# A change to a kernel

A Trainium2 kernel in raw Bass. Each change is traced through the code before it is run; then its result is given, and at the end why.

## The inputs

From the reference program:

~~~python
kernel_name = 'mk_prb_d1_jaxref_r8_8be2cf'
~~~

The reference program's inputs, by name, type and shape:

~~~text
L0_attn_x: float32 [16, 256, 128]
L0_attn_W_kv: float32 [128, 32]
L0_attn_g_kv: float32 [32]
L0_attn_W_kdec: float32 [32, 128]
L0_attn_W_vdec: float32 [32, 128]
L0_attn_W_q: float32 [128, 64]
L0_attn_W_qdec: float32 [64, 128]
L0_attn_W_krope: float32 [128, 512]
L0_attn_W_qrope: float32 [64, 512]
L0_attn_W_o: float32 [128, 128]
L0_ffn_Wg: float32 [128, 8]
L0_ffn_W1: float32 [8, 128, 512]
L0_ffn_b1: float32 [8, 512]
L0_ffn_W2: float32 [8, 512, 128]
L0_ffn_b2: float32 [8, 128]
L0_ffn_Ws1: float32 [128, 512]
L0_ffn_bs1: float32 [512]
L0_ffn_Ws2: float32 [512, 128]
L0_ffn_bs2: float32 [128]
~~~

## The kernel

This version passes the check below. Parts that the changes do not touch are left out, as marked.

~~~python
import math
from contextlib import ExitStack
import concourse.bass as bass
from concourse import mybir
F32 = mybir.dt.float32
F32R = mybir.dt.float32r
BF16 = mybir.dt.bfloat16
I32 = mybir.dt.int32
U32 = mybir.dt.uint32
ALU = mybir.AluOpType
ACT = mybir.ActivationFunctionType
AX = mybir.AxisListType
P = 128
B, T, C = 16, 256, 128
NT = T // P
TILES = B * NT
H, DC, DR = 16, 8, 32
D = DC + DR
HD = H * DC
RKV, RQ = 32, 64
E, F = 8, 512
FC = F // P
NE = E + 1
SCALE = float(D) ** -0.5
NEG = -1.0e30
KQ = 3 * D
KK = KQ + 2
GH = H // 2
PG = 4
VW = 32
V_SLOTS, P_SLOTS = 3, 8
SMW = RKV + RQ + E
LN_EPS, RMS_EPS, TOP_EPS = 1e-5, 1e-6, 1e-9
SMALL_STEPS = 13
INIT = 1 + 1 + 1 + 2
HEADS_OF = (range(0, 6), range(6, 11), range(11, 16))
TG = H // 3 + 1
HP = 3 * TG
STEPS = H
SHIFT = 6
MAX_AT = 10
ORDERS = (("q", 0), ("q", 1), ("k", 0), ("k", 1))
PROJ_AT = {4: 0, 7: 1, 10: 2, 13: 3}
PIECE_AT = {5: (0, 0), 6: (0, 1), 8: (1, 0), 9: (1, 1), 11: (2, 0), 12: (2, 1), 14: (3, 0), 15: (3, 1)}
ROPED_AT = {7: (2, 0), 10: (2, 1), 13: (2, 2), 0: (1, 3)}
TURNED_AT = {9: (2, 0, 0), 10: (2, 0, 1), 12: (2, 1, 0), 13: (2, 1, 1), 15: (2, 2, 0), 0: (1, 2, 1),
             2: (1, 3, 0), 3: (1, 3, 1)}
NEG_AT = {2: (0, 0), 10: (0, 1)}
MROWS_AT = {3: (0, 0), 11: (0, 1)}
PV_AT = {12: (0, 0), 15: (0, 1), 4: (1, 2), 7: (1, 3)}
READ_AT = {0: (1, 0), 8: (1, 1)}
BACK_AT = {1: (1, 0), 9: (1, 1)}
NORMED_AT = {2: (1, 0), 10: (1, 1)}
TURN_STEP, PUT_STEP, WO_STEP, ADD_STEP = 11, 12, 13, 14
NORM_STEP, XN_STEP, XT_STEP, XL_STEP, SM_STEP, SUM_STEP, SMALL_STEP, QK_STEP = 3, 13, 15, 0, 0, 1, 2, 3
BIAS_STEP = 6
ROUTE_AT = {3: 0, 4: 1, 7: 2, 10: 3, 13: 4, 14: 5, 15: 6}
EXP_STEP, POS_STEP = 3, 14
PIECE_STEP = 4
SPLIT_AT = {4: 0, 6: 1}
SCATTER_AT = (3, 5, 7, 10)
PROJ_UNITS = 4 * NT
# ... lines 63 to 75 left out
B_BANKS = 3
UNIT_NO = {}
# ... lines 78 to 82 left out
UNIT_AT = {k: unit for unit, k in UNIT_NO.items()}
FREE_NO = {k: sum(UNIT_AT[i][1][0] in "mt" for i in range(k % B_BANKS, k + 1, B_BANKS)) for k in UNIT_AT}
def bank_of(k):
    return k % B_BANKS
SLOTS = 4 * P
NB = (2 * TILES * P - E) // SLOTS + E
CHUNKS = TILES // 4
PASSES = [("s", 0), ("s", 1)] + [("r", i) for i in range(NB)] + [("s", c) for c in range(2, CHUNKS)]
NP = len(PASSES)
CAP = TILES * P + SLOTS
FULL = 2 * TILES * P // SLOTS
ROWS = E * CAP + (NB - FULL) * SLOTS
FILLS = E + NB - FULL
GT = 8
GROUPS = TILES // GT
SEGS = GROUPS * E
READY = [2 * GT * P * (q + 1) // SLOTS + E - 1 for q in range(GROUPS)]
ADD_AT = {17: ((0, 0),), 18: ((0, 1),), 19: ((1, 0),), 20: ((1, 1),), 21: ((2, 0),), 22: ((2, 1),), 23: ((3, 0),),
          24: ((3, 1),), 25: ((4, 0), (4, 1)), 26: ((5, 0),), 27: ((5, 1),), 28: ((6, 0),), 29: ((6, 1),),
          30: ((7, 0), (7, 1))}
STORE_AT = {19: 0, 21: 1, 27: 2, 28: 3, 29: 4, 30: 5}
TABLE = 2 * GT * E * E // 2
W_TURN = 0
X_AT = (0, 2, 8, 16, 24, 32)
LIST_AT = {(14, 5): 0, (14, 6): 1, (14, 8): 2, (14, 9): 3, (14, 12): 4, (14, 14): 5, (15, 11): 7, (15, 13): 8,
           (15, 15): 9, (16, 3): 10, (16, 5): 6}
def at_least(eng, sem, value):
    if isinstance(value, int) and value <= 0:
        return
    eng.wait_ge(sem, value)
def known(b, last=B - 1):
    return 0 <= b <= last
class Chain:
    def __init__(self, eng, sem, b, per_batch):
        self.eng, self.sem, self.b, self.per, self.n = eng, sem, b, per_batch, 0
    def add(self, ins):
        self.n += 1
        ins.then_inc(self.sem, 1)
        return self.n
    def need(self, n=None):
        self.eng.wait_ge(self.sem, self.b * self.per + (self.n if n is None else n))
def build(nc, x, W_kv, g_kv, W_kdec, W_vdec, W_q, W_qdec, W_krope, W_qrope, W_o,
# ... lines 125 to 127 left out
    parts_d = nc.dram_tensor("xn_parts", (P, 2, B * T), F32R).ap()
    rows_d = nc.dram_tensor("expert_rows", (ROWS, C), F32).ap()
    outs_d = nc.dram_tensor("expert_outs", (NB * SLOTS, C), F32).ap()
    w_d = nc.dram_tensor("weight_parts", (NE, P, 2, 2 * F), F32R).ap()
    with ExitStack() as ctx:
        def sb(name, shape, dt):
            return ctx.enter_context(nc.sbuf_tensor(name, shape, dt))
        def sem(name):
            return ctx.enter_context(nc.semaphore(name))
# ... lines 137 to 154 left out
        QK = sb("QK", [P, 2, 2, H, T], F32R)
# ... lines 156 to 190 left out
        two = sb("two", [P, GT, 2], F32)
# ... lines 192 to 204 left out
        before = sb("before", [P, P], BF16)
# ... lines 206 to 228 left out
        ws1, ws2 = (low_flat[:, n * 2 * F:(n + 1) * 2 * F] for n in range(2))
        aparts = QK[:, 0, :, :, :].rearrange("p a h t -> p (a h t)")[:, 0:2 * 2 * FC * SLOTS]\
            .rearrange("p (n a c t) -> p n a c t", n=2, a=2, c=FC)
        gy = QK[:, 1, :, :, :].rearrange("p a h t -> p (a h t)").bitcast(F32)\
            .rearrange("p (t k c) -> p t k c", t=TILES, k=2)
        vflat = vaug[:, :, :, :, :].rearrange("p n j h c -> p (n j h c)")
# ... lines 235 to 238 left out
        banks = [ctx.enter_context(nc.psum_tensor(f"bank{i}", [P, 512], F32)) for i in range(8)]
        B_PS, ST_PS, PV_PS = (banks[2], banks[3], banks[7]), banks[4:6], banks[6]
        N_X = len(X_AT) - 1
# ... lines 242 to 261 left out
        s_ms = sem("mean_square_ready")
        s_rs = sem("mean_square_inverted")
        s_xh = sem("xn_high_ready")
        s_xl = sem("xn_low_ready")
# ... lines 266 to 277 left out
        s_rk = {s: [sem(f"heads_{s}{i}_stacked") for i in range(3)] for s in "qk"}
        s_ones = sem("ones_rows_set")
        s_nm = sem("negative_max_ready")
        s_mT = sem("max_rows_ready")
# ... lines 282 to 330 left out
        WB_LOADS = 4
        def run_turns(body):
            for b in range(-3, B + 1):
                body(b, b % 2)
        def group_at(b):
            return (b - 1) // 4 if b >= 1 and b % 4 == 1 and b < B else None
        def weights_at(b):
            return b - W_TURN if 0 <= b - W_TURN < NE else None
        def first_of(m):
            kind, i = PASSES[m]
            return wb1[i % 2] if kind == "r" else ws1
        def second_of(m):
            kind, i = PASSES[m]
            return wb2[i % 2] if kind == "r" else ws2
        def is_routed(m):
            return 0 <= m < NP and PASSES[m][0] == "r"
        def is_shared(m):
            return 0 <= m < NP and PASSES[m][0] == "s"
        def stored_before(b, par):
            return 8 * (b - par)
        def scores_of(b, s):
            return (b, s - SHIFT) if s >= SHIFT else (b - 1, s - SHIFT + H)
        def scattered_at(b, s):
            if 2 <= b < 14 and s in SCATTER_AT:
                return (b - 2) // 4, ((b - 2) % 4 * len(SCATTER_AT) + SCATTER_AT.index(s),)
            if b in (14, 15) and s % 2 == 0:
                return GROUPS - 1, ((b - 14) * 8 + s // 2,)
            return None, ()
        def raw_no(beta, order, half):
            return 8 * beta + 2 * order + half
        def side_of(order):
            return ORDERS[order][0]
        @block.sync
        def _(sp):
            sp.dma_start(xres[:, 0:X_AT[1], :], x_d[:, 0:X_AT[1], :]).then_inc(s_x[0], 16)
            sp.dma_start(raw_sm[:, 0:RKV], W_kv).then_inc(s_wm, 16)
            sp.dma_start(raw_sm[:, RKV:RKV + RQ], W_q).then_inc(s_wm, 16)
            sp.dma_start(raw_sm[:, RKV + RQ:SMW], Wg).then_inc(s_wm, 16)
            sp.dma_start(raw_kr, W_krope).then_inc(s_wk, 16)
            for dst, src in ((raw_kv[:, 0:HD], W_kdec), (raw_kv[:, HD:2 * HD], W_vdec), (g_rep, g_kv.rearrange("(r a) -> r a", a=1))):
                rows, cols = src.shape
                sp.dma_start(dst, src.unsqueeze(0).to_broadcast([3, rows, cols])).then_inc(s_wk, 16)
            rope_v = rope.rearrange("(j p) c -> p j c", p=P)
            sp.dma_start(cosx[:, :, :], rope_v[:, :, 0:D]).then_inc(s_wr, 16)
            sp.dma_start(sins[:, :, :], rope_v[:, :, D:D + DR]).then_inc(s_wr, 16)
            sp.dma_start(wo[:, :], W_o).then_inc(s_wr, 16)
            for n in range(1, N_X):
                at = slice(X_AT[n], X_AT[n + 1])
                sp.dma_start(xres[:, at, :], x_d[:, at, :]).then_inc(s_x[n], 16)
            sp.dma_start(braw[0:E * FC, :], b1.rearrange("e (c p) -> (e c) p", p=P)).then_inc(s_wb, 16)
            sp.dma_start(braw[E * FC:NE * FC, :], bs1.rearrange("(c p) -> c p", p=P)).then_inc(s_wb, 16)
            sp.dma_start(braw[NE * FC:NE * FC + E, :], b2).then_inc(s_wb, 16)
            sp.dma_start(braw[NE * FC + E:NE * FC + NE, :], bs2.rearrange("(a h) -> a h", a=1)).then_inc(s_wb, 16)
            def load_raw(e):
                w1_src = W1[e] if e < E else Ws1
                w2_src = W2[e] if e < E else Ws2
                at_least(sp, s_wlo, 2 * e)
                sp.dma_start(w_raw[:, 0:F], w1_src).then_inc(s_wl, 16)
                sp.dma_start(w_raw[:, F:2 * F].rearrange("p (c h) -> p c h", c=FC),
                             w2_src.rearrange("(c p) h -> p c h", p=P)).then_inc(s_wl, 16)
            load_raw(0)
            def restack(beta, side, i):
                n, heads = "qk".index(side), HEADS_OF[i]
                if i == 0:
                    k = UNIT_NO[beta, ("t", 2 * n + 1, 1)]
                    sp.wait_ge(s_bfree[bank_of(k)], FREE_NO[k])
                at_least(sp, s_st, (beta - 2) * H + heads[-1] + 1)
                for row, part in enumerate((hs, hs, ls) if side == "q" else (hs, ls, hs)):
                    sp.dma_start(QK[row * D:(row + 1) * D, beta % 2, n, heads[0]:heads[-1] + 1, :].bitcast(F32),
                                 part[i * D:(i + 1) * D, n, 0:len(heads), :].bitcast(F32)).then_inc(s_rk[side][i], 16)
            def turn(b, par):
                if known(b + 2):
                    sp.wait_ge(s_xh, b + 3)
                    sp.wait_ge(s_xl, b + 3)
                    sp.dma_start(parts_d[:, :, (b + 2) * T:(b + 3) * T].bitcast(F32),
                                 xhl[:, par, :, :].bitcast(F32)).then_inc(s_xst[par], 16)
                if known(b + 1):
                    if b == -1:
                        sp.wait_ge(s_ones, 1)
                    restack(b + 1, "k", 0)
                    restack(b + 1, "q", 2)
                    restack(b + 1, "k", 1)
                    restack(b + 1, "k", 2)
                e = weights_at(b)
                if e is not None:
                    sp.wait_ge(s_whi, 2 * (e + 1))
                    sp.wait_ge(s_wlo, 2 * (e + 1))
                    for part in range(2):
                        sp.dma_start(w_d[e, :, part, :].bitcast(F32), w_split[part][:, :].bitcast(F32)).then_inc(s_wst, 16)
                    if e + 1 < NE:
                        load_raw(e + 1)
                if known(b + 2):
                    for i in range(2):
                        restack(b + 2, "q", i)
            run_turns(turn)
            for i in range(2):
                sp.wait_ge(s_xst[i], 8 * B)
            sp.wait_ge(s_wst, 2 * 16 * NE)
            for side in "qk":
                for i in range(3):
                    sp.wait_ge(s_rk[side][i], 16 * 3 * B)
            sp.wait_ge(s_pfill, B * PROJ_UNITS)
            sp.dma_start(ws1.bitcast(F32), w_d[E, :, 0, :].bitcast(F32)).then_inc(s_ws, 16)
            sp.dma_start(ws2.bitcast(F32), w_d[E, :, 1, :].bitcast(F32)).then_inc(s_ws, 16)
            def load_chunk(m):
                if not is_shared(m):
                    return
                c = PASSES[m][1]
                sp.dma_start(xT[m % 2].bitcast(F32), parts_d[:, :, c * SLOTS:(c + 1) * SLOTS].bitcast(F32)).then_inc(s_xc[c % 2], 16)
            def load_rows(r):
                if r < NB:
                    row = sp.value_load(block_row[0:1, r:r + 1], min_val=0, max_val=ROWS - SLOTS)
                    sp.dma_start(xb[r % 2], rows_d[bass.ds(row, SLOTS), :].rearrange("(p i) c -> p i c", i=4)).then_inc(s_xb[r % 2], 16)
            def load_weights(r, part):
                if r < NB:
                    e = sp.value_load(block_e[0:1, r:r + 1], min_val=0, max_val=E - 1)
                    src = w_d[bass.ds(e, 1), :, part, :].rearrange("a p c -> (a p) c").bitcast(F32)
                    to, landed = ((wb1, s_w1), (wb2, s_w2))[part]
                    sp.dma_start(to[r % 2][:, :].bitcast(F32), src).then_inc(landed[r % 2], 16)
            load_chunk(0)
            load_chunk(1)
            sp.wait_ge(s_free, 1)
            for i in range(FILLS):
                at = sp.value_load(fill_row[0:1, i:i + 1], min_val=0, max_val=ROWS - SLOTS) if i < E else \
                    E * CAP + (i - E) * SLOTS
                sp.dma_start(rows_d[bass.ds(at, SLOTS), :].rearrange("(p i) c -> p i c", i=4),
                             zeros[:, :].unsqueeze(1).to_broadcast([P, 4, C])).then_inc(s_fill, 16)
            for q in range(GROUPS):
                sp.wait_ge(s_sc[q], 16 * 2 * GT)
            sp.wait_ge(s_tab, 1)
            sp.wait_ge(s_fill, 16 * FILLS)
            for r in range(2):
                load_rows(r)
                load_weights(r, 0)
                load_weights(r, 1)
            def after_hidden(m):
                if m < NP:
                    sp.wait_ge(s_l1, (m + 1) * FC)
                    if is_routed(m):
                        load_weights(PASSES[m][1] + 2, 0)
                    load_chunk(m + 2)
            def after_turn(m):
                if is_routed(m):
                    sp.wait_ge(s_xt, PASSES[m][1] + 1)
                    load_rows(PASSES[m][1] + 2)
            def after_out(m):
                if is_routed(m):
                    sp.wait_ge(s_l2, m + 1)
                    load_weights(PASSES[m][1] + 2, 1)
            def store_y(m):
                if is_routed(m):
                    r = PASSES[m][1]
                    sp.wait_ge(s_ye, m + 1)
                    sp.dma_start(outs_d[r * SLOTS:(r + 1) * SLOTS, :].rearrange("(p i) c -> p i c", i=4), yb[r % 2])\
                        .then_inc(s_yst[r % 2], 16)
            def store_chunk(c):
                sp.wait_ge(s_fin, c + 1)
                sp.wait_ge(s_ye, PASSES.index(("s", c)) + 1)
                sp.dma_start(out_d[:, 4 * c:4 * c + 4, :], xres[:, 4 * c:4 * c + 4, :]).then_inc(s_out, 16)
            after_hidden(0)
            for m in range(NP):
                after_turn(m + 2)
                after_hidden(m + 1)
                after_out(m)
                store_y(m - 1)
                if m in STORE_AT:
                    store_chunk(STORE_AT[m])
            for c in range(len(STORE_AT), CHUNKS):
                store_chunk(c)
            sp.wait_ge(s_out, 16 * CHUNKS)
        @block.gpsimd
        def _(pool):
            nc.gpsimd.memset(ident[:, :], 0.0).then_inc(s_const, 1)
            nc.gpsimd.memset(mask_qk[:, :], 0.0).then_inc(s_const, 1)
            nc.gpsimd.memset(tri8[:, :, :], 1.0).then_inc(s_const, 1)
            nc.gpsimd.memset(before[:, :], 1.0).then_inc(s_const, 1)
            nc.gpsimd.memset(every[:, :], 1.0).then_inc(s_const, 1)
            nc.gpsimd.iota(steps_i[:, :], pattern=[[1, SEGS + 1]], base=0, channel_multiplier=0).then_inc(s_const, 1)
            pool.wait_ge(s_const, 6)
            nc.gpsimd.affine_select(out=ident[:, :], in_=ident[:, :], compare_op=ALU.not_equal, fill=1.0,
                                    base=0, pattern=[[-1, P]], channel_multiplier=1).then_inc(s_const, 1)
            nc.gpsimd.affine_select(out=mask_qk[:, :], in_=mask_qk[:, :], compare_op=ALU.is_ge, fill=NEG,
                                    base=0, pattern=[[-1, P]], channel_multiplier=1).then_inc(s_const, 1)
            nc.gpsimd.affine_select(out=tri8[:, :, :], in_=tri8[:, :, :], compare_op=ALU.is_gt, fill=0.0,
                                    base=0, pattern=[[1, E], [-1, E]], channel_multiplier=0).then_inc(s_const, 1)
            nc.gpsimd.affine_select(out=before[:, :], in_=before[:, :], compare_op=ALU.is_gt, fill=0.0,
                                    base=0, pattern=[[1, P]], channel_multiplier=-1).then_inc(s_const, 1)
            nc.gpsimd.memset(mhalf[:, :], -0.5).then_inc(s_pre, 1)
            nc.gpsimd.memset(unit[:, :], 1.0).then_inc(s_pre, 1)
            nc.gpsimd.memset(wsm[:, :].bitcast(F32), 0.0).then_inc(s_pre, 1)
            nc.gpsimd.memset(wqb[:, :, :].bitcast(F32), 0.0).then_inc(s_pre, 1)
            pool.wait_ge(s_pre, 4)
            pool.wait_ge(s_var, 1)
            nc.gpsimd.tensor_tensor(rstd[:, :], rstd[:, :], mhalf[:, :], ALU.pow).then_inc(s_rstd, 1)
            nc.gpsimd.memset(vflat, 0.0).then_inc(s_init, 1)
            pool.wait_ge(s_init, 1)
            nc.gpsimd.memset(vflat.rearrange("p (n c) -> p n c", c=VW)[:, :, DC:DC + 1], 1.0).then_inc(s_init, 1)
            nc.gpsimd.memset(zeros[:, :], 0.0).then_inc(s_init, 1)
            for n in range(2):
                nc.gpsimd.memset(r[n][:, H:HP, :], 0.0).then_inc(s_init, 1)
            pool.wait_ge(s_init, INIT)
            nc.gpsimd.memset(QK[3 * P // 4:KK, :, 1, :, :].bitcast(F32), 1.0).then_inc(s_ones, 1)
            pool.wait_ge(s_ones, 1)
            def add_turned(beta, order):
                n = order % 2
                pool.wait_ge(s_pfree[1], 4 * beta + order + 1)
                if side_of(order) == "q":
                    pool.wait_ge(s_pfree[0], 4 * beta + order + 1)
                nc.gpsimd.tensor_tensor(r[n][:, 0:H, DC:D], r[n][:, 0:H, DC:D], t2[n][:, :, :], ALU.add).then_inc(s_rot, 1)
            def split_weights(e, part):
                raw, high = w_raw[:, part * F:(part + 1) * F], w_split[part][:, 0:F]
                if part == 0:
                    pool.wait_ge(s_wl, 32 * (e + 1))
                    at_least(pool, s_wst, 32 * e)
                nc.gpsimd.tensor_tensor(high, raw, unit[:, 0:1].to_broadcast([P, F]), ALU.mult).then_inc(s_whi, 1)
                pool.wait_ge(s_whi, 2 * e + part + 1)
                nc.gpsimd.tensor_tensor(w_split[part][:, F:2 * F], raw, high, ALU.subtract).then_inc(s_wlo, 1)
            def turn(b, par):
                for s in range(STEPS):
                    if s in ROPED_AT:
                        ahead, order = ROPED_AT[s]
                        if known(b + ahead):
                            add_turned(b + ahead, order)
                    if known(b + 3) and b > -3 and s == NORM_STEP:
                        pool.wait_ge(s_var, b + 4)
                        nc.gpsimd.tensor_tensor(rstd[:, :], rstd[:, :], mhalf[:, :], ALU.pow).then_inc(s_rstd, 1)
                    if known(b + 2) and s == SUM_STEP:
                        pool.wait_ge(s_ms, b + 3)
                        nc.gpsimd.tensor_tensor(rs[:, :], rs[:, :], mhalf[:, :], ALU.pow).then_inc(s_rs, 1)
                    if weights_at(b) is not None and s in SPLIT_AT:
                        split_weights(weights_at(b), SPLIT_AT[s])
                    q, picks = scattered_at(b, s)
                    for pick in picks:
                        t, k = q * GT + pick // 2, pick % 2
                        if pick == 0:
                            pool.wait_ge(s_idx, q + 1)
                        if q == GROUPS - 1:
                            bb, h = scores_of(b, s)
                            pool.wait_ge(s_st, bb * H + h + 1)
                        nc.gpsimd.indirect_dma_start(
                            out=rows_d, out_offset=bass.IndirectOffsetOnAxis(ap=place_of[:, t, k:k + 1], axis=0),
                            in_=xn[:, t, :], in_offset=None).then_inc(s_sc[q], 16)
            run_turns(turn)
            pool.wait_ge(s_pv, H // PG * B)
            pool.wait_ge(s_back, 1)
            for q in range(GROUPS):
                for n in range(2):
                    pool.wait_ge(s_yst[n], 16 * ((READY[q] + 1 - n) // 2))
                for t in range(q * GT, (q + 1) * GT):
                    if q < GROUPS - 1:
                        m = PASSES.index(("r", READY[q] - 1)) + 2 + (t - q * GT) // 2
                        if t % 2 == 0:
                            pool.wait_ge(s_l1, (m + 1) * FC)
                        else:
                            pool.wait_ge(s_l2, m)
                    for k in range(2):
                        nc.gpsimd.indirect_dma_start(
                            out=gy[:, t, k, :], out_offset=None, in_=outs_d[0:READY[q] * SLOTS, :],
                            in_offset=bass.IndirectOffsetOnAxis(ap=out_at[:, t, k:k + 1], axis=0)).then_inc(s_g[t // 4], 16)
        @block.scalar
        def _(sc):
            act_f = nc.scalar.activation
            for dst, src in ((raw_qr, W_qrope), (raw_qd, W_qdec)):
                rows, cols = src.shape
                sc.dma_start(dst[0:2 * rows, :], src.unsqueeze(0).to_broadcast([2, rows, cols])).then_inc(s_wq, 16)
            sc.wait_ge(s_const, 10)
            act_f(identr[:, :], ident[:, :], ACT.Copy).then_inc(s_cast, 1)
            act_f(identb[:, :], ident[:, :], ACT.Copy).then_inc(s_cast, 1)
            def part_heads(beta, order, half):
                side, j = ORDERS[order]
                k, n = UNIT_NO[beta, ("t", order, half)], "qk".index(side)
                ps = B_PS[bank_of(k)][0:KQ, 0:TG // 2 * P].rearrange("p (g t) -> p g t", t=P)
                sc.wait_ge(s_bfill, k + 1)
                for i in range(3):
                    at_least(sc, s_rk[side][i], 16 * 3 * beta)
                act_f(hs[0:KQ, n, half * TG // 2:(half + 1) * TG // 2, j * P:(j + 1) * P], ps,
                      ACT.Copy).then_inc(s_hi, 1)
            def put_max(beta, half):
                k = UNIT_NO[beta, ("n", half)]
                sc.wait_ge(s_bfill, k + 1)
                at_least(sc, s_mrow[half], 16 * beta)
                act_f(mT[:, half, :], B_PS[bank_of(k)][0:2 * GH, 0:T], ACT.Copy).then_inc(s_mT, 1)
                sc.wait_ge(s_mT, 2 * beta + half + 1)
                sc.dma_start(QK[KQ:KK, beta % 2, 0, half * GH:(half + 1) * GH, :].bitcast(F32),
                             mT[:, half, :].bitcast(F32)).then_inc(s_mrow[half], 16)
            def turn(b, par):
                for s in range(STEPS):
                    bb, h = scores_of(b, s)
                    if known(bb):
                        n = bb * H + h
                        sc.wait_ge(s_st, n + 1)
                        at_least(sc, s_pv, n // PG - 1)
                        act_f(prob[:, h % P_SLOTS, :], ST_PS[h % 2][:, P:4 * P], ACT.Exp, scale=SCALE).then_inc(s_exp, 1)
                    if s in READ_AT:
                        back, pair = READ_AT[s]
                        bb = b - back
                        if known(bb):
                            sc.wait_ge(s_pv, 4 * bb + 2 * pair + 2)
                            at_least(sc, s_bk, 2 * bb + pair)
                            act_f(heads_out[:, :], PV_PS[:, :], ACT.Copy).then_inc(s_ev, 1)
                    if s == PUT_STEP and known(b - 1):
                        k = UNIT_NO[b - 1, ("o",)]
                        sc.wait_ge(s_bfill, k + 1)
                        act_f(oT[:, :], B_PS[bank_of(k)][:, 0:T], ACT.Copy).then_inc(s_oT, 1)
                    if b == -2 and s == BIAS_STEP:
                        sc.wait_ge(s_biasT, 1)
                        act_f(bias[:, 0:NE * FC + E], banks[5][:, 0:NE * FC + E], ACT.Copy).then_inc(s_bias, 1)
                        act_f(bias[:, NE * FC + E:], banks[5][:, NE * FC + E:NE * FC + NE], ACT.Copy, scale=0.1)\
                            .then_inc(s_bias, 1)
                    for ahead, what in units_at(s):
                        if known(b + ahead) and what[0] == "t":
                            part_heads(b + ahead, *what[1:])
                        if known(b + ahead) and what[0] == "n":
                            put_max(b + ahead, what[1])
                    if known(b + 2) and s in PROJ_AT and side_of(PROJ_AT[s]) == "k":
                        order = PROJ_AT[s]
                        _, j = ORDERS[order]
                        sc.wait_ge(s_pfill, (b + 2) * PROJ_UNITS + 2 * order + 1)
                        at_least(sc, s_pv, H // PG * (b + 2 - V_SLOTS + 1))
                        if b == -2:
                            sc.wait_ge(s_init, INIT)
                        act_f(vaug[:, (b + 2) % V_SLOTS, j, :, 0:DC],
                              banks[0][:, HD:2 * HD].rearrange("p (h d) -> p h d", h=H), ACT.Copy).then_inc(s_v, 1)
                        sc.wait_ge(s_bfill, UNIT_NO[b + 2, ("t", order - 2, 1)] + 1)
                        act_f(r[j][:, 0:H, 0:DC], banks[0][:, 0:HD].rearrange("p (h d) -> p h d", h=H),
                              ACT.Copy).then_inc(s_pfree[0], 1)
                    if known(b + 3) and s == XT_STEP:
                        sc.wait_ge(s_afill, (b + 3) * 3 + 1)
                        at_least(sc, s_xst[(par + 1) % 2], stored_before(b + 3, (par + 1) % 2))
                        at_least(sc, s_pfill, (b + 2) * PROJ_UNITS)
                        act_f(xhl[:, (par + 1) % 2, 0, :], banks[0][:, 0:T], ACT.Copy).then_inc(s_xh, 1)
                    if known(b + 2) and s == SM_STEP:
                        sc.wait_ge(s_afill, (b + 2) * 3 + 2)
                        at_least(sc, s_small, b + 2)
                        act_f(smt[:, :, :], banks[1][:, :].rearrange("p (j c) -> p j c", j=NT)[:, :, 0:SMW],
                              ACT.Copy).then_inc(s_smh, 1)
                    if known(b + 2) and s == QK_STEP:
                        sc.wait_ge(s_afill, (b + 2) * 3 + 3)
                        at_least(sc, s_pfill, (b + 2) * PROJ_UNITS)
                        act_f(qsT[:, :, :], banks[0][:, 0:T].rearrange("p (j t) -> p j t", j=NT),
                              ACT.Copy).then_inc(s_smT, 1)
                        act_f(ksT[:, :, :], banks[0][0:3 * RKV, T:2 * T].rearrange("p (j t) -> p j t", j=NT),
                              ACT.Copy).then_inc(s_smT, 1)
                    if group_at(b) is not None and s == EXP_STEP:
                        sc.wait_ge(s_rt, group_at(b) + 1)
                        act_f(pr[:, :, :], pr[:, :, :], ACT.Exp).then_inc(s_exr, 1)
            run_turns(turn)
            def block_high(m):
                if not is_routed(m):
                    return
                sc.wait_ge(s_xt, PASSES[m][1] + 1)
                at_least(sc, s_l1, (m - 1) * FC)
                act_f(xT[m % 2][:, 0, :], banks[6][:, :], ACT.Copy).then_inc(s_xth, 1)
            def bias_of(m, c):
                kind, i = PASSES[m]
                if kind == "r":
                    return bsel[:, i, c:c + 1]
                at = E * FC + c if c < FC else NE * FC + E
                return bias[:, at:at + 1]
            def activate(m):
                if m >= NP:
                    return
                for c in range(FC):
                    sc.wait_ge(s_l1, m * FC + c + 1)
                    at_least(sc, s_alo, (m - 1) * FC + c + 1)
                    act_f(act[c], banks[c][:, :], ACT.Silu, bias=bias_of(m, c)).then_inc(s_act[c], 1)
                    for d in ((), (0,), (1,), ())[c]:
                        if d == 0:
                            at_least(sc, s_l2, m - 1)
                        sc.wait_ge(s_act[d], m + 1)
                        act_f(aparts[:, m % 2, 0, d, :], act[d], ACT.Copy).then_inc(s_ahi[d], 1)
            def add_bias(m):
                sc.wait_ge(s_l2, m + 1)
                at_least(sc, s_tr, m - 1)
                act_f(yT[m % 2], banks[4 + m % 2][:, :], ACT.Identity, scale=1.0 if is_routed(m) else 0.1,
                      bias=bias_of(m, FC)).then_inc(s_yt, 1)
            sc.wait_ge(s_bsel, 1)
            activate(0)
            for m in range(NP):
                if m:
                    add_bias(m - 1)
                block_high(m + 2)
                activate(m + 1)
            add_bias(NP - 1)
        @block.vector
        def _(dve):
            V = nc.vector
            steps = Chain(dve, c_s, 0, 0)
            def placed(to, of):
                return [(to[:, i::3, :][:, 0:len(heads), :], of[:, heads[0]:heads[-1] + 1, :])
                        for i, heads in enumerate(HEADS_OF)]
            by_head = lambda t: t.rearrange("p (h d) -> p h d", h=H)
            def split_small():
                dve.wait_ge(s_wm, 16 * 3)
                dve.wait_ge(s_pre, 4)
                steps.add(V.tensor_copy(wsm[:, 0:SMW], raw_sm))
                steps.need()
                V.tensor_tensor(wsm[:, P:P + SMW], raw_sm, wsm[:, 0:SMW], ALU.subtract).then_inc(s_wsplit["small"], 1)
            def split_query():
                dve.wait_ge(s_wq, 16 * 2)
                for to, of in placed(wqa[:, :, 0:DC], by_head(raw_qd)) + placed(wqa[:, :, DC:D], by_head(raw_qr)):
                    steps.add(V.tensor_copy(to, of))
                steps.need()
                for cols, part in ((slice(0, DC), raw_qd), (slice(DC, D), raw_qr)):
                    for (to, of), (high, _) in zip(placed(wqb[0:RQ, :, cols], by_head(part[0:RQ, :])),
                                                   placed(wqa[0:RQ, :, cols], by_head(part[0:RQ, :]))):
                        ins = V.tensor_tensor(to, of, high, ALU.subtract)
                        ins.then_inc(s_wsplit["query"], 1)
            def split_key():
                rows3 = slice(2 * RKV, 3 * RKV)
                dve.wait_ge(s_wk, 16 * 4)
                steps.add(V.tensor_scalar(raw_kv, raw_kv, g_rep, None, ALU.mult))
                for to, of in placed(by_head(wkr[:, 0, :]), by_head(raw_kr)):
                    steps.add(V.tensor_copy(to, of))
                steps.need()
                steps.add(V.tensor_copy(kv_hi, raw_kv))
                for (to, of), (high, _) in zip(placed(by_head(wkr[:, 1, :]), by_head(raw_kr)),
                                               placed(by_head(wkr[:, 0, :]), by_head(raw_kr))):
                    steps.add(V.tensor_tensor(to, of, high, ALU.subtract))
                for to, of in placed(by_head(wkv[0:2 * RKV, 0:HD]), by_head(raw_kv[0:2 * RKV, 0:HD])):
                    steps.add(V.tensor_copy(to, of))
                steps.add(V.tensor_copy(wkv[0:2 * RKV, HD:2 * HD], raw_kv[0:2 * RKV, HD:2 * HD]))
                steps.need()
                for (to, of), (_, high) in zip(placed(by_head(wkv[rows3, 0:HD]), by_head(raw_kv[rows3, 0:HD])),
# ... lines 755 to 760 left out
            def set_lists():
                steps.add(V.tensor_copy(seg_no[:, :], steps_i[:, :]))
                steps.need()
                steps.add(V.tensor_scalar(ebase[:, :], seg_no[:, 0:E], float(CAP), None, ALU.mult))
                steps.add(V.tensor_scalar(steps_c[:, :], seg_no[:, 0:E], float(SLOTS), None, ALU.mult))
                steps.add(V.tensor_copy(expert_no[:, 0:SEGS].rearrange("p (q e) -> p q e", e=E),
                                        seg_no[:, 0:E].unsqueeze(1).to_broadcast([P, GROUPS, E])))
                steps.add(V.memset(expert_no[:, SEGS:SEGS + 1], 0.0))
                steps.need()
# ... lines 770 to 785 left out
            def normalised(b):
                i = b * NT
                dve.wait_ge(s_rstd, b + 1)
                at_least(dve, s_afill, 3 * b - 2)
                for j in range(NT):
                    at = slice(i + j, i + j + 1) if isinstance(b, int) else bass.ds(i + j, 1)
                    V.tensor_scalar(xn[:, at, :], xres[:, at, :], mv[:, j, 0:1], rstd[:, j:j + 1],
                                    ALU.subtract, ALU.mult).then_inc(s_xn, 1)
# ... lines 794 to 809 left out
            def small_stacks(b, steps):
                kv, qc = smt[:, :, 0:RKV], smt[:, :, RKV:RKV + RQ]
                dve.wait_ge(s_rs, b + 1)
                steps.add(V.tensor_tensor(kv, kv, rs[:, :].unsqueeze(2).to_broadcast([P, NT, RKV]), ALU.mult))
                steps.need()
                steps.add(V.tensor_copy(ks[:, :, 0:3:2, :], kv.unsqueeze(2).to_broadcast([P, NT, 2, RKV])))
                steps.need()
                steps.add(V.tensor_tensor(ks[:, :, 1, :], kv, ks[:, :, 0, :], ALU.subtract))
                V.tensor_tensor(qs[:, :, 1, :], qc, qs[:, :, 0, :], ALU.subtract).then_inc(s_small, 1)
# ... lines 819 to 839 left out
            def turned(ps, heads, j, bank):
                hh, n = DR // 2, heads.stop - heads.start
                V.tensor_tensor(t2[j][:, heads, 0:hh], ps[:, :, hh:DR],
                                sins[:, j, 0:hh].unsqueeze(1).to_broadcast([P, n, hh]), ALU.mult)
                V.tensor_tensor(t2[j][:, heads, hh:DR], ps[:, :, 0:hh],
                                sins[:, j, hh:DR].unsqueeze(1).to_broadcast([P, n, hh]), ALU.mult)\
                    .then_inc(s_pfree[bank], 1)
            def head_max(beta, h):
                k = UNIT_NO[beta, ("m", h)]
                dve.wait_ge(s_bfill, k + 1)
                V.tensor_reduce(mx[:, 0:3, h], B_PS[bank_of(k)][:, 0:3 * P].rearrange("p (a c) -> p a c", a=3),
                                AX.X, ALU.max).then_inc(s_bfree[bank_of(k)], 1)
            def take_low(beta, order, half):
                side, j = ORDERS[order]
                k = UNIT_NO[beta, ("t", order, half)]
                at = (slice(0, KQ), "qk".index(side), slice(half * TG // 2, (half + 1) * TG // 2), slice(j * P, (j + 1) * P))
                dve.wait_ge(s_hi, raw_no(beta, order, half) + 1)
                V.tensor_tensor(ls[at], B_PS[bank_of(k)][0:KQ, 0:TG // 2 * P].rearrange("p (g t) -> p g t", t=P), hs[at],
                                ALU.subtract).then_inc(s_bfree[bank_of(k)], 1)
# ... lines 859 to 944 left out
            def take(used, *shape):
                n = math.prod(shape)
                t = work[:, used[0]:used[0] + n]
                used[0] += n
                return t if len(shape) == 1 else t.rearrange("p (a c) -> p a c", c=shape[1]) if len(shape) == 2 else \
                    t.rearrange("p (a c d) -> p a c d", c=shape[1], d=shape[2])
# ... lines 951 to 1045 left out
            def turn(b, par):
                for s in range(STEPS):
# ... lines 1048 to 1086 left out
                    if known(b + 2):
                        if s == SUM_STEP:
                            small_products(b + 2, small[b + 2])
                        if s == SMALL_STEP:
# ... lines 1091 to 1114 left out
            def block_low(m):
                if not is_routed(m):
                    return
                dve.wait_ge(s_xth, PASSES[m][1] + 1)
                V.tensor_tensor(xT[m % 2][:, 1, :], banks[6][:, :], xT[m % 2][:, 0, :], ALU.subtract).then_inc(s_xtl, 1)
            def activation_low(m):
                if m >= NP:
                    return
                for c in range(FC):
                    high = aparts[:, m % 2, 0, c, :]
                    if c >= 2:
                        dve.wait_ge(s_act[c], m + 1)
                        at_least(dve, s_l2, m - 1)
                        V.tensor_copy(high, act[c]).then_inc(s_ahi[c], 1)
                    dve.wait_ge(s_ahi[c], m + 1)
                    V.tensor_tensor(aparts[:, m % 2, 1, c, :], act[c], high, ALU.subtract).then_inc(s_alo, 1)
            def read_out(m):
                dve.wait_ge(s_tr, m + 1)
                turned = banks[7][:, :].rearrange("p (i c) -> p i c", i=4)
                kind, i = PASSES[m]
                if kind == "r":
                    at_least(dve, s_yst[i % 2], 16 * (i // 2))
                    V.tensor_copy(yb[i % 2], turned).then_inc(s_ye, 1)
                else:
                    if m > 1:
                        dve.wait_ge(s_fin, i + 1)
                    chunk = xres[:, 4 * i:4 * i + 4, :]
                    V.tensor_tensor(chunk, turned, chunk, ALU.add).then_inc(s_ye, 1)
# ... lines 1143 to 1166 left out
        def _(pe):
# ... lines 1168 to 1170 left out
            def head_scores(b, h, par):
                ps, n = ST_PS[h % 2], b * H + h
                q, k = QK[0:KK, par, 0, h, :], QK[0:KK, par, 1, h, :]
                if h % GH == 0:
                    pe.wait_ge(s_mrow[h // GH], 16 * (b + 1))
                at_least(pe, s_exp, n - 1)
                mm(ps[:, 0:T], k[:, P:T], q, start=True, stop=False, skip_group_check=True)
                mm(ps[:, T:2 * T], k[:, 0:P], q, start=False, stop=False, skip_group_check=True)
                diag = ps[:, P:3 * P].rearrange("p (a c) -> p a c", a=2)
                mm(diag, mask_qk[:, :], identb[:, :].unsqueeze(1).to_broadcast([P, 2, P]), start=False, stop=True,
                   skip_group_check=True).then_inc(s_st, 1)
# ... lines 1182 to 1198 left out
            def turn_heads(b, pair):
                pe.wait_ge(s_ev, 2 * b + pair + 1)
                for i in range(4):
                    ins = nc.tensor.transpose(PV_PS[:, i * P:(i + 1) * P], heads_out[:, i * P:(i + 1) * P], ident[:, :])
                ins.then_inc(s_bk, 1)
            def turn_normed(b):
                k = UNIT_NO[b, ("o",)]
                pe.wait_ge(s_on, 2 * (b + 1))
                bank_free(k)
                for j in range(NT):
                    ins = nc.tensor.transpose(B_PS[bank_of(k)][:, j * P:(j + 1) * P], oT[:, j * P:(j + 1) * P], ident[:, :])
                ins.then_inc(s_bfill, 1)
            def output_projection(b):
                k = UNIT_NO[b, ("w",)]
                pe.wait_ge(s_oT, b + 1)
                bank_free(k)
                for j in range(NT):
                    ins = mm(B_PS[bank_of(k)][:, j * P:(j + 1) * P], oT[:, j * P:(j + 1) * P], wo[:, :], start=True, stop=True)
                ins.then_inc(s_bfill, 1)
            def bank_free(k):
                if k < B_BANKS:
                    return
                beta, what = UNIT_AT[k - B_BANKS]
                if what[0] == "n":
                    pe.wait_ge(s_mT, 2 * beta + what[1] + 1)
                elif what[0] == "o":
                    pe.wait_ge(s_oT, beta + 1)
                elif what[0] == "w":
                    pe.wait_ge(s_acc, beta + 1)
                else:
                    pe.wait_ge(s_bfree[bank_of(k)], FREE_NO[k - B_BANKS])
# ... lines 1230 to 1242 left out
            def scores_for_max(beta, h):
                k, par = UNIT_NO[beta, ("m", h)], beta % 2
                ps = B_PS[bank_of(k)]
                q, kk = QK[0:KQ, par, 0, h, :], QK[0:KQ, par, 1, h, :]
                for i, heads in enumerate(HEADS_OF):
                    if h == heads[0]:
# ... lines 1249 to 1256 left out
            def turn_maxima(beta, half):
                k = UNIT_NO[beta, ("n", half)]
                pe.wait_ge(s_nm, 2 * beta + half + 1)
                bank_free(k)
                for j in range(NT):
                    ins = nc.tensor.transpose(B_PS[bank_of(k)][0:2 * GH, j * P:(j + 1) * P].bitcast(F32R),
                                              nhl[:, half, j, :, :].rearrange("p a h -> p (a h)"), identr[:, :])
                ins.then_inc(s_bfill, 1)
# ... lines 1265 to 1378 left out
            def turn_block(m):
                if not is_routed(m):
                    return
                r = PASSES[m][1]
                pe.wait_ge(s_xb[r % 2], 16 * (r // 2 + 1))
                at_least(pe, s_xtl, r)
                for i in range(4):
                    ins = nc.tensor.transpose(banks[6][:, i * P:(i + 1) * P], xb[r % 2][:, i, :], ident[:, :])
                ins.then_inc(s_xt, 1)
# ... lines 1388 to 1421 left out
            def turn_out(m):
                if m == 0:
                    pe.wait_ge(s_acc, B)
                pe.wait_ge(s_yt, m + 1)
                at_least(pe, s_ye, m)
                for i in range(4):
                    ins = nc.tensor.transpose(banks[7][:, i * P:(i + 1) * P], yT[m % 2][:, i * P:(i + 1) * P], ident[:, :])
                ins.then_inc(s_tr, 1)
# ... lines 1430 to 1436 left out
_INS = ['L0_attn_x', 'L0_attn_W_kv', 'L0_attn_g_kv', 'L0_attn_W_kdec', 'L0_attn_W_vdec', 'L0_attn_W_q',
        'L0_attn_W_qdec', 'L0_attn_W_krope', 'L0_attn_W_qrope', 'L0_attn_W_o', 'L0_ffn_Wg', 'L0_ffn_W1',
        'L0_ffn_b1', 'L0_ffn_W2', 'L0_ffn_b2', 'L0_ffn_Ws1', 'L0_ffn_bs1', 'L0_ffn_Ws2', 'L0_ffn_bs2']
def rope_table(np):
    inv_freq = 1.0 / 10000.0 ** (np.arange(0, DR, 2, dtype=np.float32) / DR)
    freqs = np.outer(np.arange(T, dtype=np.float32), inv_freq)
    cos, sin = np.cos(freqs), np.sin(freqs)
    return np.concatenate([np.ones((T, DC)), cos, cos, -sin, sin], -1).astype(np.float32)
def kernel(**inputs):
# ... lines 1446 to 1450 left out
    for name in _INS:
        a = np.ascontiguousarray(inputs[name])
        arrays[f"in_{name}"] = a
        args.append(nc.dram_tensor(f"in_{name}", a.shape, mybir.dt.from_np(a.dtype), kind="ExternalInput").ap())
    table = rope_table(np)
    arrays["in_rope"] = table
    args.append(nc.dram_tensor("in_rope", table.shape, F32, kind="ExternalInput").ap())
    args.append(nc.dram_tensor("out", (B, T, C), F32, kind="ExternalOutput").ap())
# ... lines 1459 to 1462 left out
~~~

## The check

Each version is built for the chip and then run in the instruction-level simulator with its race detector on. The run must end, and the outputs must be finite and agree with the reference within bounds. A version can fail by a data race, a semaphore race, a deadlock, NaN or inf, wrong values, a read of memory that it has not written, or a refusal by the build. The simulator fills memory that was never written with NaN and refuses most reads of bytes that still belong to an earlier tile.

## Change 1, to the kernel above

~~~diff
--- before.py
+++ after.py
@@ -529,8 +529,6 @@
             for n in range(2):
                 nc.gpsimd.memset(r[n][:, H:HP, :], 0.0).then_inc(s_init, 1)
             pool.wait_ge(s_init, INIT)
-            nc.gpsimd.memset(QK[3 * P // 4:KK, :, 1, :, :].bitcast(F32), 1.0).then_inc(s_ones, 1)
-            pool.wait_ge(s_ones, 1)
             def add_turned(beta, order):
                 n = order % 2
                 pool.wait_ge(s_pfree[1], 4 * beta + order + 1)
@@ -551,6 +549,10 @@
                         ahead, order = ROPED_AT[s]
                         if known(b + ahead):
                             add_turned(b + ahead, order)
+                    if b == -2 and s == SUM_STEP + 1:
+                        pool.wait_ge(s_rs, 1)
+                        nc.gpsimd.memset(QK[3 * P // 4:KK, :, 1, :, :].bitcast(F32), 1.0).then_inc(s_ones, 1)
+                        pool.wait_ge(s_ones, 1)
                     if known(b + 3) and b > -3 and s == NORM_STEP:
                         pool.wait_ge(s_var, b + 4)
                         nc.gpsimd.tensor_tensor(rstd[:, :], rstd[:, :], mhalf[:, :], ALU.pow).then_inc(s_rstd, 1)
~~~

### Trace

1. The diff, hunk by hunk.
 - Hunk 1 removes two Pool lines before the turns: the memset of `QK[3 * P // 4:KK, :, 1, :, :]` to 1.0 with `.then_inc(s_ones, 1)`, and Pool's own `wait_ge(s_ones, 1)`.
 - Hunk 2 puts the same two lines inside Pool's `turn`, under `b == -2 and s == SUM_STEP + 1`, behind a new `wait_ge(s_rs, 1)`. It touches QK partitions 96 to 121, side k, both parities, and the semaphores `s_ones` and `s_rs`.

2. How often does the new block run? `run_turns` covers b from -3 to 16, and s covers 0 to 15. With `SUM_STEP` = 1, the block runs exactly once, at b = -2, s = 2. `s_ones` therefore still receives one increment and ends at 1, the value its waiters ask for.

3. Can `wait_ge(s_rs, 1)` be met? One step earlier, at b = -2, s = 1, `known(b + 2)` is `known(0)`, which is true. Pool then issues the `pow` on `rs` with `.then_inc(s_rs, 1)`, taking the count from 0 to 1. The next increment is Pool's own at b = -1, s = 1, after this wait in program order. Only one increment can meet the wait, so it raises no semaphore ambiguity.

4. Could the later `s_ones` close a cycle? The printed waiter is SP, under `if b == -1`, before `restack(0, "k", 0)`. Pool reaches the memset once `s_ms` is at least 1, which comes from batch 0's small products. ACT's `smt` copy at b = -2, s = 0 waits for `s_afill` 2, and at_least drops its zero `s_small` value. SP's turns -3 and -2 come before its `s_ones` wait, so their stores and q restacks do not need it. Pool at b = -2 before s = 2 has only the s = 0 entry of `ROPED_AT`, which names beta -1 and is skipped. The body of `small_products` is left out, but the old code needed the same `s_ms` value for the same `pow`. No printed path from `s_ms` back to `s_ones` exists.

5. Do the ones overwrite restacked keys? The third k row block occupies partitions 80 to 119, so 96 to 119 overlap the memset. At SP's b = -2, `known(b + 1)` is `known(-1)`, false, so no k restack happens. `restack(0, "q", 0)` and `restack(0, "q", 1)` do run then, but write index `n` = 0, while the memset writes index 1. The first k restack is at b = -1, after the wait for `s_ones`; batch 1's follows on SP at b = 0. The Trainium skill on DMA says that the issuing engine's wait on a semaphore is what orders a dependent DMA, and that wait is present. Closed by `sp.wait_ge(s_ones, 1)`.

6. Do readers of partitions 120 and 121 see the ones? `head_scores` reads `QK[0:KK, par, 1, h, :]`, starting with batch 0 at b = 0, s = 6 by `scores_of`. It waits on `s_mrow`, filled by `put_max`'s DMA, which follows `s_bfill` for the transposed maxima of batch 0. Those maxima need scores over the k restacks, and these were issued after `s_ones`. The `s_rk` waits inside `scores_for_max` are partly left out, but nothing in the move alters them. Parity 1 is filled by the same single memset, well before batch 1.

7. Did the removed Pool wait protect anything else? `pool.wait_ge(s_init, INIT)` stays, with INIT = 5, so `vaug`, `zeros` and the `r` padding are still complete before Pool's turns. Later ACT and DVE writes to those buffers use `s_init` and other counts, not `s_ones`. ACT's `put_max` writes side 0 of QK only. The late aliases `aparts` and `gy` belong to the expert phase.

8. What are the Pool neighbours? Before it is the `pow` on `rs`; afterwards at s = 3 is the `pow` on `rstd`, in other buffers. The skill's warning that consecutive Pool instructions do not synchronise the Q7 cores matters only for shared bytes; there are none, and waits on both sides are present. The operand is unchanged: a start at partition 96, 26 partitions, an SBUF memset.

9. Weighing: the riskiest access is the delayed memset against the k restacks on partitions 96 to 119. SP's `s_ones` wait at b = -1 orders it, and the Pool side depends on nothing behind that wait. The forecast is that the version passes; the remaining doubt lies in left-out consumers of `s_ones`.

Verdict before the run: it passes the check (chance of passing: 94 in 100).

### Result

The version passed the check. It also gave the right result on a Trainium2 chip.

## Why change 1 passed

A near version failed with a data race:

~~~text
RaceCondition: Serialization hazard (Pool instruction with Q7 core 6 writing SBUF partitions 96-111 then Pool instruction with Q7 core 0 writing SBUF partitions 96-111): the earlier instruction is Pool instruction #26 and engine Pool is only synchronized with Pool instructions through #25 when the current instruction issues; two Q7 cores both reading, or both writing, the same 16 SBUF partitions at the same time can corrupt data and hang the Pool engine (seen on trn2 hardware). Make the Pool engine wait for the earlier instruction's completion before it issues the current one.
Earlier instruction:
[cut]
~~~

From that version to this one:

~~~diff
--- before.py
+++ after.py
@@ -551,5 +551,7 @@
                             add_turned(b + ahead, order)
                     if b == -2 and s == SUM_STEP + 1:
+                        pool.wait_ge(s_rs, 1)
                         nc.gpsimd.memset(QK[3 * P // 4:KK, :, 1, :, :].bitcast(F32), 1.0).then_inc(s_ones, 1)
+                        pool.wait_ge(s_ones, 1)
                     if known(b + 3) and b > -3 and s == NORM_STEP:
                         pool.wait_ge(s_var, b + 4)
~~~

The memset on `QK[3 * P // 4:KK, :, 1, :, :]` starts at partition 96, so Q7 core 0 writes partitions 96-111. In an operand that starts at partition 0, core 6 writes those partitions.

The near version's message names that pairing: core 6 in Pool instruction #26, then core 0. The earlier one is likely `nc.gpsimd.tensor_tensor(rs[:, :], rs[:, :], mhalf[:, :], ALU.pow).then_inc(s_rs, 1)`, the Pool instruction that stands just before at s = 1. The buffers differ; the rule, taken from the message, counts partitions and not bytes: Pool must wait for the earlier instruction's completion.

`pool.wait_ge(s_rs, 1)` supplies that wait here. In the kernel before the change `pool.wait_ge(s_init, INIT)` did so at the old place.

`pool.wait_ge(s_ones, 1)` guards the other side: at s = 3 the `pow` on `rstd` would put core 6 on 96-111 behind the memset's core 0, and its `s_var` wait does not count the memset. The near version lacked both waits, but the printed message shows only the first side; no version with only one wait is shown.

The key restacks stay ordered by SP's `sp.wait_ge(s_ones, 1)` at b = -1.

The trace in hindsight. The forecast was right, but the deciding hazard was not reasoned out. Step 8 came nearest, noting that "waits on both sides are present". It is false where it says the Q7 warning "matters only for shared bytes": by the message, two cores writing the same 16 partitions, 96-111, are enough, whatever the buffers. Step 3 examined `s_rs` only for whether it can be met and without ambiguity, and step 9 ranked the key restacks as riskiest although the near version failed inside Pool. The counts in steps 2 to 7 hold on recount. Steps 4 and 6 rested partly on `small_products`, which is left out, and `scores_for_max`, which is partly left out; the pass settles in the simulator the doubts over a cycle and over unseen consumers of `s_ones`, and the chip run gave the right result.

To carry over. When a Pool instruction whose operand starts at a partition other than 0 is moved between Pool instructions that start at 0, work out which Q7 core serves each 16 partitions and check that Pool waits for completion before it and after it, even where the buffers differ.
